# First raw-Bass version of a two-layer pre-norm GNN kernel: node tables, gather, edge MLP, sorted-free scatter-add, softmax-weighted graph convolution, hand-written semaphores

A Trainium2 kernel in raw Bass, reviewed for correctness before it was run.

## The reference

~~~python
import numpy as np
import jax
import jax.numpy as jnp
def _softmax(x, axis=-1):
    return jax.nn.softmax(x, axis=axis)
def _gelu(x):
    return jax.nn.gelu(x, approximate=True)
def _silu(x):
    return jax.nn.silu(x)
def _sigmoid(x):
    return jax.nn.sigmoid(x)
def _layernorm(x, axis=-1, eps=1e-05):
    m = jnp.mean(x, axis=axis, keepdims=True)
    v = jnp.var(x, axis=axis, keepdims=True)
    return (x - m) / jnp.sqrt(v + eps)
def _scatter_add(tgt, idx, src, axis=0):
    return tgt.at[idx].add(src)
def _segment_sum(src, seg, n):
    return jax.ops.segment_sum(src, seg, n)
kernel_name = 'mk_gnn_preln_d2_gnn_r32_623a99'
def setup_inputs(seed: int=0):
    np.random.seed(seed)
    _w = jnp.asarray
    def _rec_inputs():
        import jax
        import jax.numpy as jnp
        _gk = jax.random.key(seed)
        x = -0.000202 + 1 * jax.random.normal(jax.random.fold_in(_gk, 1), (3125, 64), jnp.float32)
        _s = jax.random.randint(jax.random.fold_in(_gk, 2), (50000,), 0, 3125, jnp.int32)
        _d = jax.random.randint(jax.random.fold_in(_gk, 3), (50000,), 0, 3125, jnp.int32)
        _loop = jnp.arange(3125, dtype=jnp.int32)
        src = jnp.concatenate([_s, _d, _loop])
        dst = jnp.concatenate([_d, _s, _loop])
        _o = jnp.argsort(dst, stable=True)
        src = src[_o]
        dst = dst[_o]
        edge_attr_64 = -8.16379e-05 + 0.999858 * jax.random.normal(jax.random.fold_in(_gk, 12), (103125, 64), jnp.float32)
        edge_weight = jax.random.uniform(jax.random.fold_in(_gk, 13), (103125,), jnp.float32, 0.0, 0.0625)
        return (x, src, dst, edge_attr_64, edge_weight)
    x, src, dst, edge_attr_64, edge_weight = _rec_inputs()
    def _L0_gnn_setup():
        import jax, jax.numpy as jnp
        import numpy as np
        N = 3125
        E = 50000
        DN = 64
        DE = 64
        def _w(k, shape):
            fan_in = shape[0]
            return jax.random.normal(k, shape, dtype=jnp.float32) / np.sqrt(fan_in)
        key = jax.random.key(seed)
        ks = jax.random.split(key, 12)
        x = jax.random.normal(ks[0], (N, DN), dtype=jnp.float32)
        e = jax.random.normal(ks[1], (E, DE), dtype=jnp.float32)
        senders = jax.random.randint(ks[2], (E,), 0, N)
        receivers = jax.random.randint(ks[3], (E,), 0, N)
        return {'x': x, 'e': e, 'senders': senders, 'receivers': receivers, 'We1': _w(ks[4], (DE + 2 * DN, DE)), 'be1': jnp.zeros((DE,), jnp.float32), 'We2': _w(ks[5], (DE, DE)), 'be2': jnp.zeros((DE,), jnp.float32), 'We3': _w(ks[6], (DE, DE)), 'be3': jnp.zeros((DE,), jnp.float32), 'Wn1': _w(ks[7], (DN + DE, DN)), 'bn1': jnp.zeros((DN,), jnp.float32), 'Wn2': _w(ks[8], (DN, DN)), 'bn2': jnp.zeros((DN,), jnp.float32), 'Wn3': _w(ks[9], (DN, DN)), 'bn3': jnp.zeros((DN,), jnp.float32)}
    _L0_gnn_all = _L0_gnn_setup()
    _L0_gnn_in = {k: v for k, v in _L0_gnn_all.items() if k in ('We1', 'be1', 'We2', 'be2', 'We3', 'be3', 'Wn1', 'bn1', 'Wn2', 'bn2', 'Wn3', 'bn3')}
    del _L0_gnn_all
    def _L1_gnn_setup():
        import jax, jax.numpy as jnp
        import numpy as np
        V = 3125
        C = 64
        D = 64
        W = 8
        DEG = 16
        E = V * DEG
        key = jax.random.key(seed)
        k = jax.random.split(key, 6)
        data = jax.random.normal(k[0], (V, C), dtype=jnp.float32)
        edge_src = jnp.repeat(jnp.arange(V, dtype=jnp.int32), DEG)
        edge_dst = jax.random.randint(k[1], (E,), 0, V, dtype=jnp.int32)
        edge_vals = jnp.full((E,), 1.0 / DEG, dtype=jnp.float32)
        var_u = 0.1 * jax.random.normal(k[2], (C, W), dtype=jnp.float32)
        var_c = 0.1 * jax.random.normal(k[3], (W,), dtype=jnp.float32)
        var_w = 0.1 * jax.random.normal(k[4], (W, C, D), dtype=jnp.float32)
        var_b = 0.1 * jax.random.normal(k[5], (D,), dtype=jnp.float32)
        return {'data': data, 'edge_src': edge_src, 'edge_dst': edge_dst, 'edge_vals': edge_vals, 'var_u': var_u, 'var_c': var_c, 'var_w': var_w, 'var_b': var_b}
    _L1_gnn_all = _L1_gnn_setup()
    _L1_gnn_in = {k: v for k, v in _L1_gnn_all.items() if k in ('var_u', 'var_c', 'var_w', 'var_b')}
    del _L1_gnn_all
    return {'x': x, 'src': src, 'dst': dst, 'edge_attr_64': edge_attr_64, 'edge_weight': edge_weight, 'L0_gnn_We1': _L0_gnn_in['We1'], 'L0_gnn_be1': _L0_gnn_in['be1'], 'L0_gnn_We2': _L0_gnn_in['We2'], 'L0_gnn_be2': _L0_gnn_in['be2'], 'L0_gnn_We3': _L0_gnn_in['We3'], 'L0_gnn_be3': _L0_gnn_in['be3'], 'L0_gnn_Wn1': _L0_gnn_in['Wn1'], 'L0_gnn_bn1': _L0_gnn_in['bn1'], 'L0_gnn_Wn2': _L0_gnn_in['Wn2'], 'L0_gnn_bn2': _L0_gnn_in['bn2'], 'L0_gnn_Wn3': _L0_gnn_in['Wn3'], 'L0_gnn_bn3': _L0_gnn_in['bn3'], 'L1_gnn_var_u': _L1_gnn_in['var_u'], 'L1_gnn_var_c': _L1_gnn_in['var_c'], 'L1_gnn_var_w': _L1_gnn_in['var_w'], 'L1_gnn_var_b': _L1_gnn_in['var_b']}
def reference(x, src, dst, edge_attr_64, edge_weight, L0_gnn_We1, L0_gnn_be1, L0_gnn_We2, L0_gnn_be2, L0_gnn_We3, L0_gnn_be3, L0_gnn_Wn1, L0_gnn_bn1, L0_gnn_Wn2, L0_gnn_bn2, L0_gnn_Wn3, L0_gnn_bn3, L1_gnn_var_u, L1_gnn_var_c, L1_gnn_var_w, L1_gnn_var_b):
    import jax
    import jax.numpy as jnp
    def _L0_gnn_ref(x, e, senders, receivers, We1, be1, We2, be2, We3, be3, Wn1, bn1, Wn2, bn2, Wn3, bn3):
        import jax, jax.numpy as jnp
        import numpy as np
        N = 3125
        E = 50000
        DN = 64
        DE = 64
        def _w(k, shape):
            fan_in = shape[0]
            return jax.random.normal(k, shape, dtype=jnp.float32) / np.sqrt(fan_in)
        h = jnp.concatenate([e, x[senders], x[receivers]], axis=-1)
        h = jax.nn.relu(h @ We1 + be1)
        h = jax.nn.relu(h @ We2 + be2)
        e_new = h @ We3 + be3
        agg = jax.ops.segment_sum(e_new, receivers, num_segments=N)
        g = jnp.concatenate([x, agg], axis=-1)
        g = jax.nn.relu(g @ Wn1 + bn1)
        g = jax.nn.relu(g @ Wn2 + bn2)
        x_new = g @ Wn3 + bn3
        return x_new
    def _L1_gnn_ref(data, edge_src, edge_dst, edge_vals, var_u, var_c, var_w, var_b):
        import jax, jax.numpy as jnp
        import numpy as np
        V = 3125
        C = 64
        D = 64
        W = 8
        DEG = 16
        E = V * DEG
        num_v = data.shape[0]
        x_u = data @ var_u
        x_v = data @ -var_u
        logits = x_u[edge_src] + x_v[edge_dst] + var_c
        q = jax.nn.softmax(logits, axis=-1)
        x_sep = data[edge_dst] * edge_vals[:, None]
        y = jnp.zeros((num_v, var_w.shape[-1]), dtype=data.dtype)
        for m in range(var_c.shape[0]):
            agg = jax.ops.segment_sum(q[:, m:m + 1] * x_sep, edge_src, num_segments=num_v)
            y = y + agg @ var_w[m]
        return y + var_b
    h = jnp.maximum(_layernorm(x, axis=-1), 0.0)
    x = x + _L0_gnn_ref(h, edge_attr_64, src, dst, L0_gnn_We1, L0_gnn_be1, L0_gnn_We2, L0_gnn_be2, L0_gnn_We3, L0_gnn_be3, L0_gnn_Wn1, L0_gnn_bn1, L0_gnn_Wn2, L0_gnn_bn2, L0_gnn_Wn3, L0_gnn_bn3)
    h = jnp.maximum(_layernorm(x, axis=-1), 0.0)
    x = x + _L1_gnn_ref(h, src, dst, edge_weight, L1_gnn_var_u, L1_gnn_var_c, L1_gnn_var_w, L1_gnn_var_b)
    return x
_drawn_inputs = setup_inputs
def setup_inputs(seed=0):
    import zlib
    import numpy as np
    out = dict(_drawn_inputs(seed))
    spreads = {'L0_gnn_be1': (0.0, 0.1),
     'L0_gnn_be2': (0.0, 0.1),
     'L0_gnn_be3': (0.0, 0.1),
     'L0_gnn_bn1': (0.0, 0.683),
     'L0_gnn_bn2': (0.0, 0.678),
     'L0_gnn_bn3': (0.0, 0.378)}
    factors = {'edge_weight': 8.0, 'L1_gnn_var_u': 8.0, 'L1_gnn_var_c': 8.0, 'L1_gnn_var_b': 2.732}
    for name, (base, spread) in spreads.items():
        noise = np.random.default_rng([zlib.crc32(name.encode()), seed]).standard_normal(out[name].shape)
        drawn = base * np.exp(spread * noise) if base else spread * noise
        out[name] = jnp.asarray(drawn.astype(out[name].dtype))
    for name, factor in factors.items():
        out[name] = (out[name] * factor).astype(out[name].dtype)
    return out
~~~

## The kernel

A first version; none has passed the check yet.

The kernel computes both residual graph layers on one core. It projects nodes once into DRAM tables, gathers rows per edge in groups of three 125-edge tiles, and merges duplicate destinations inside a tile with an equality-matrix matmul. It then accumulates into three DRAM sum tables with an indirect add. Biases ride on a constant-one row, and edge counts ride on a constant-one column so that the last edge matmul can move behind the segment sum. Five engine streams run double-buffered loops ordered by monotonic semaphores.

~~~python
from contextlib import ExitStack
import concourse.bass as bass
from concourse import mybir
F32 = mybir.dt.float32
I32 = mybir.dt.int32
ALU = mybir.AluOpType
ACT = mybir.ActivationFunctionType
AX_X = mybir.AxisListType.X
N = 3125
E = 103125
D = 64
M = 8
P = 125
NB = N // P
NT = E // P
TG = 3
NG = NT // TG
GE = TG * P
PAIRS = NG // 2
TRASH = N
ROWS = N + P
IC = 75
NIC = NT // IC
DC = D + 1
ZC = M * D + M
CB = 4
NCH = -(-NB // CB)
CW = CB * P
EPS = 1e-5
def chunk_blocks(c):
    return range(c * CB, min(NB, c * CB + CB))
def chunk_cols(c):
    return c * CW, min(N, c * CW + CW)
def build_gnn(nc, a, out):
    tA = nc.dram_tensor("table_src", (N, D), F32, kind="Internal").ap()
    tB = nc.dram_tensor("table_dst", (N, D), F32, kind="Internal").ap()
    tU = nc.dram_tensor("table_logit_src", (N, M), F32, kind="Internal").ap()
    tZ = nc.dram_tensor("table_value_dst", (N, ZC), F32, kind="Internal").ap()
    sum0 = [nc.dram_tensor(f"sum0_{q}", (ROWS, DC), F32, kind="Internal").ap() for q in range(TG)]
    sum1 = [nc.dram_tensor(f"sum1_{q}", (ROWS, D), F32, kind="Internal").ap() for q in range(TG)]
    with ExitStack() as ctx:
        def sb(name, shape, dt=F32):
            return ctx.enter_context(nc.sbuf_tensor(name, shape, dt))
        def sem(name):
            return ctx.enter_context(nc.semaphore(name))
        bank = [ctx.enter_context(nc.psum_tensor(f"bank{k}", [128, 512], F32)) for k in range(8)]
        ident = sb("ident", [128, 128])
        tri = sb("tri", [P, P])
        trash = sb("trash", [P, 1])
        w_ab = sb("w_ab", [DC, 2 * D])
        w_ex = sb("w_ex", [128, D])
        w2 = sb("w2", [DC, D])
        w3 = sb("w3", [DC, D])
        wn1h = sb("wn1h", [DC, D])
        wn1a = sb("wn1a", [D, D])
        wn2 = sb("wn2", [DC, D])
        wn3 = sb("wn3", [DC, D])
        w_z = sb("w_z", [D, M, D])
        w_u = sb("w_u", [DC, 2 * M])
        vb = sb("vb", [P, D])
        eps_col = sb("eps_col", [P, 1])
        raw = sb("raw", [IC, 3, NIC, P])
        rawi = sb("rawi", [IC, 2, NIC, P], I32)
        src_i = sb("src_i", [P, NT + 2 * TG], I32)
        dst_i = sb("dst_i", [P, NT + 2 * TG], I32)
        src_f = sb("src_f", [P, NT])
        dst_f = sb("dst_f", [P, NT])
        wgt = sb("wgt", [P, NT])
        x = sb("x", [P, NB, D])
        xc = sb("xc", [P, NB, D])
        h = sb("h", [P, NB, D])
        sq = sb("sq", [P, NB, D])
        st = sb("st", [P, 6, NB])
        hT = sb("hT", [DC, N])
        nT1 = sb("nT1", [DC, N])
        nT2 = sb("nT2", [DC, N])
        ab = sb("ab", [P, NB, 2 * D])
        sm = sb("sm", [P, TG, NB, DC])
        zero = sb("zero", [P, NB + 1, DC])
        zrow = sb("zrow", [P, 2, ZC])
        urow = sb("urow", [P, NB, M])
        X = sb("X", [P, 2, TG, 2 * D])
        Y = sb("Y", [P, 2, TG, D])
        XT = sb("XT", [128, 2, GE])
        H1 = sb("H1", [DC, 2, GE])
        H2 = sb("H2", [P, 2, TG, DC])
        KB = sb("KB", [P, 2, GE], I32)
        S = sb("S", [P, 2, TG, P])
        SL = sb("SL", [P, TG, P])
        dd = sb("dd", [P, 4, TG])
        C = sb("C", [P, 2, TG, DC])
        C1 = sb("C1", [P, 2, TG, D])
        slot_s = sb("slot_s", [P, 2, TG], I32)
        slot_d = sb("slot_d", [P, 2, TG], I32)
        slot_c = sb("slot_c", [P, 2, TG], I32)
        U = sb("U", [P, 2, TG, M])
        Z = sb("Z", [P, 2, TG, ZC])
        L = sb("L", [P, 2, TG, M])
        EX = sb("EX", [P, 2, TG, M])
        r4 = sb("r4", [P, 4, TG])
        weights_in = sem("weights_in")
        idx_in = sem("idx_in")
        x_in = sem("x_in")
        const_ready = sem("const_ready")
        pool_memset = sem("pool_memset")
        dve_step = sem("dve_step")
        act_step = sem("act_step")
        pe_step = sem("pe_step")
        zero_out = sem("zero_out")
        table_out = sem("table_out")
        z_out = [sem(f"z_out{k}") for k in range(2)]
        sums_in = sem("sums_in")
        y_out = sem("y_out")
        rows_in = [[sem(f"rows_in{l}_{j}") for j in range(2)] for l in range(2)]
        gat_a = [[[sem(f"gather{l}_a{j}{q}") for q in range(TG)] for j in range(2)] for l in range(2)]
        gat_b = [[[sem(f"gather{l}_b{j}{q}") for q in range(TG)] for j in range(2)] for l in range(2)]
        scat = [[sem(f"scatter{l}_{q}") for q in range(TG)] for l in range(2)]
        retired = [sem(f"retired{l}") for l in range(2)]
        pool_go = sem("pool_go")
        slots_ready = [sem(f"slots_ready{l}") for l in range(2)]
        dve_g = [sem(f"dve_group{l}") for l in range(2)]
        act_g = [sem(f"act_group{l}") for l in range(2)]
        pe_g = [sem(f"pe_group{l}") for l in range(2)]
        D0_S, D0_SL, D0_CNT, D0_ONE, D0_OFF, D0_MUL, D0_IDX, D0_SUM, D0_C, DVE0 = *range(1, 10), 9
        A0_XT, A0_H1, A0_H2, ACT0 = 1, 2, 3, 3
        P0_T, P0_H1, P0_H2, P0_C, PE0 = 1, 2, 3, 4, 4
        (D1_S, D1_SL, D1_CNT, D1_ONE, D1_OFF, D1_MUL, D1_IDX, D1_LOG, D1_MAX, D1_SUB, D1_SUM, D1_REC, D1_QS,
         D1_QW, D1_Z, D1_C, DVE1) = *range(1, 17), 16
        A1_EXP, ACT1 = 1, 1
        P1_C, PE1 = 1, 1
        class Steps:
            def __init__(self):
                self.n, self.at = 0, {}
            def add(self, *names):
                for name in names:
                    self.n += 1
                    self.at[name] = self.n
        dv, ac, pe_ = Steps(), Steps(), Steps()
        dv.add("rawf", "ones0", "ones1", "ones2", "onesH1", "onesH2", "neg_u", "pads", "padd")
        for k in range(6):
            dv.add(("turned", k), ("turned_f", k))
        dv.add("mean", "xc", "sq", "var", "rstd", "norm", "relu")
        for c in range(NCH):
            dv.add(("ab", c))
        dv.add("s01", "s012")
        for c in range(NCH):
            dv.add(("agg", c))
        for c in range(NCH):
            dv.add(("x1", c))
        dv.add("mean'", "xc'", "sq'", "var'", "rstd'", "norm'", "relu'")
        for b in range(NB):
            dv.add(("z", b), ("u", b))
        dv.add("y01", "y012", "yx", "y")
        ac.add("std")
        for c in range(NCH):
            ac.add(("hT", c))
        for c in range(NCH):
            ac.add(("sT", c))
        for c in range(NCH):
            ac.add(("g1", c))
        for c in range(NCH):
            ac.add(("g2", c))
        ac.add("std'")
        for c in range(NCH):
            ac.add(("h'T", c))
        for k in range(6):
            pe_.add(("turn", k))
        for c in range(NCH):
            pe_.add(("hT", c))
        for c in range(NCH):
            pe_.add(("ab", c))
        for c in range(NCH):
            pe_.add(("sT", c))
        for s in ("agg", "g1", "g2", "x1"):
            for c in range(NCH):
                pe_.add((s, c))
        for c in range(NCH):
            pe_.add(("h'T", c))
        for b in range(NB):
            pe_.add(("z", b))
        def done_dve(eng, name):
            eng.wait_ge(dve_step, dv.at[name])
        def done_act(eng, name):
            eng.wait_ge(act_step, ac.at[name])
        def done_pe(eng, name):
            eng.wait_ge(pe_step, pe_.at[name])
        edge_in = a["edge_attr_64"]
        nodes = "(b p) f -> p b f"
        WL = 19
        block = ctx.enter_context(nc.Block())
        @block.sync
        def _(sp):
            sp.dma_start(rawi[:, 0], a["src"].rearrange("(c q p) -> q c p", q=IC, p=P)).then_inc(idx_in, 16)
            sp.dma_start(rawi[:, 1], a["dst"].rearrange("(c q p) -> q c p", q=IC, p=P)).then_inc(idx_in, 16)
            sp.dma_start(raw[:, 2], a["edge_weight"].rearrange("(c q p) -> q c p", q=IC, p=P)).then_inc(idx_in, 16)
            sp.dma_start(x[:], a["x"].rearrange(nodes, p=P)).then_inc(x_in, 16)
            We1 = a["L0_gnn_We1"]
            loads = [
                (w_ex[0:D, :], We1[0:D, :]),
                (w_ab[0:D, 0:D], We1[D:2 * D, :]),
                (w_ab[0:D, D:2 * D], We1[2 * D:3 * D, :]),
                (w_ab[D:DC, 0:D], a["L0_gnn_be1"].unsqueeze(0)),
                (w2[0:D, :], a["L0_gnn_We2"]), (w2[D:DC, :], a["L0_gnn_be2"].unsqueeze(0)),
                (w3[0:D, :], a["L0_gnn_We3"]), (w3[D:DC, :], a["L0_gnn_be3"].unsqueeze(0)),
                (wn1h[0:D, :], a["L0_gnn_Wn1"][0:D, :]), (wn1h[D:DC, :], a["L0_gnn_bn1"].unsqueeze(0)),
                (wn1a[:], a["L0_gnn_Wn1"][D:2 * D, :]),
                (wn2[0:D, :], a["L0_gnn_Wn2"]), (wn2[D:DC, :], a["L0_gnn_bn2"].unsqueeze(0)),
                (wn3[0:D, :], a["L0_gnn_Wn3"]), (wn3[D:DC, :], a["L0_gnn_bn3"].unsqueeze(0)),
                (w_z[:], a["L1_gnn_var_w"].rearrange("m c d -> c m d")),
                (w_u[0:D, M:2 * M], a["L1_gnn_var_u"]), (w_u[D:DC, M:2 * M], a["L1_gnn_var_c"].unsqueeze(0)),
                (vb[:], a["L1_gnn_var_b"].partition_broadcast(P)),
            ]
            sp.wait_ge(pool_memset, 1)
            for dst, src in loads:
                sp.dma_start(dst, src).then_inc(weights_in, 16)
            for q in range(TG):
                sp.dma_start(sum0[q].rearrange(nodes, p=P), zero[:]).then_inc(zero_out, 16)
                sp.dma_start(sum1[q].rearrange(nodes, p=P), zero[:, :, 0:D]).then_inc(zero_out, 16)
            done_dve(sp, ("ab", NCH - 1))
            sp.dma_start(tA.rearrange(nodes, p=P), ab[:, :, 0:D]).then_inc(table_out, 16)
            sp.dma_start(tB.rearrange(nodes, p=P), ab[:, :, D:2 * D]).then_inc(table_out, 16)
            def rows0(i, j):
                g = 2 * i + j
                sp.wait_ge(pe_g[0], g * PE0 + P0_T)
                sp.wait_ge(dve_g[0], g * DVE0 + D0_S)
                sp.dma_start(X[:, j, :, 0:D], edge_in[bass.ds(g * GE, GE), :].rearrange("(q p) f -> p q f", p=P)
                             ).then_inc(rows_in[0][j], 16)
                sp.dma_start(KB[:, j, :], a["dst"][bass.ds(g * GE, GE)].partition_broadcast(P)
                             ).then_inc(rows_in[0][j], 16)
            with sp.Fori(0, PAIRS) as i:
                rows0(i, 0)
                rows0(i, 1)
            rows0(PAIRS, 0)
            for q in range(TG):
                sp.wait_ge(scat[0][q], 16 * NG)
            for q in range(TG):
                sp.dma_start(sm[:, q], sum0[q][0:N, :].rearrange(nodes, p=P)).then_inc(sums_in, 16)
            for b in range(NB):
                done_dve(sp, ("u", b))
                sp.dma_start(tZ[b * P:(b + 1) * P, :], zrow[:, b % 2, :]).then_inc(z_out[b % 2], 16)
            sp.dma_start(tU.rearrange(nodes, p=P), urow[:]).then_inc(table_out, 16)
            def rows1(i, j):
                g = 2 * i + j
                sp.wait_ge(dve_g[1], g * DVE1 + D1_S)
                sp.dma_start(KB[:, j, :], a["src"][bass.ds(g * GE, GE)].partition_broadcast(P)
                             ).then_inc(rows_in[1][j], 16)
            with sp.Fori(0, PAIRS) as i:
                rows1(i, 0)
                rows1(i, 1)
            rows1(PAIRS, 0)
            for q in range(TG):
                sp.wait_ge(scat[1][q], 16 * NG)
            for q in range(TG):
                sp.dma_start(sm[:, q, :, 0:D], sum1[q][0:N, :].rearrange(nodes, p=P)).then_inc(sums_in, 16)
            done_dve(sp, "y")
            sp.dma_start(out.rearrange(nodes, p=P), h[:]).then_inc(y_out, 16)
            sp.wait_ge(y_out, 16)
        @block.gpsimd
        def _(pool):
            pool.memset(w_ab[:], 0.0)
            pool.memset(w_u[:], 0.0)
            pool.memset(zero[:], 0.0).then_inc(pool_memset, 1)
            pool.memset(ident[:], 0.0).then_inc(const_ready, 1)
            pool.wait_ge(const_ready, 1)
            pool.affine_select(out=ident[:], in_=ident[:], compare_op=ALU.not_equal, fill=1.0, base=0,
                               pattern=[[-1, 128]], channel_multiplier=1).then_inc(const_ready, 1)
            pool.wait_ge(const_ready, 2)
            pool.memset(tri[:], 1.0).then_inc(const_ready, 1)
            pool.wait_ge(const_ready, 3)
            pool.affine_select(out=tri[:], in_=tri[:], compare_op=ALU.is_gt, fill=0.0, base=0,
                               pattern=[[-1, P]], channel_multiplier=1).then_inc(const_ready, 1)
            pool.iota(trash[:], [[0, 1]], base=TRASH, channel_multiplier=1,
                      allow_small_or_imprecise_dtypes=True).then_inc(const_ready, 1)
            def gathers(l, i, j):
                g = 2 * i + j
                pool.wait_ge(slots_ready[l], g + 1)
                pool.sem_inc(pool_go, 1)
                for q in range(TG):
                    to_a = X[:, j, q, D:2 * D] if l == 0 else U[:, j, q, :]
                    to_b = Y[:, j, q, :] if l == 0 else Z[:, j, q, :]
                    pool.indirect_dma_start(to_a, None, tA if l == 0 else tU,
                                            bass.IndirectOffsetOnAxis(ap=slot_s[:, j, q:q + 1], axis=0)
                                            ).then_inc(gat_a[l][j][q], 16)
                    pool.indirect_dma_start(to_b, None, tB if l == 0 else tZ,
                                            bass.IndirectOffsetOnAxis(ap=slot_d[:, j, q:q + 1], axis=0)
                                            ).then_inc(gat_b[l][j][q], 16)
            def scatters(l, i, j):
                g = 2 * i + j
                for q in range(TG):
                    pool.wait_ge(scat[l][q], 16 * g)
                    pool.sem_inc(retired[l], 1)
                pool.wait_ge(dve_g[l], g * (DVE0, DVE1)[l] + (D0_C, D1_C)[l] + 2 * (DVE0, DVE1)[l])
                pool.sem_inc(pool_go, 1)
                for q in range(TG):
                    pool.indirect_dma_start((sum0, sum1)[l][q],
                                            bass.IndirectOffsetOnAxis(ap=slot_c[:, j, q:q + 1], axis=0),
                                            (C, C1)[l][:, j, q, :], None, compute_op=ALU.add
                                            ).then_inc(scat[l][q], 16)
            for l in range(2):
                if l == 0:
                    pool.wait_ge(table_out, 32)
                    pool.wait_ge(zero_out, 16 * 2 * TG)
                else:
                    pool.wait_ge(table_out, 48)
                    pool.wait_ge(z_out[0], 16 * (NB - NB // 2))
                    pool.wait_ge(z_out[1], 16 * (NB // 2))
                gathers(l, 0, 0)
                with pool.Fori(0, PAIRS) as i:
                    gathers(l, i, 1)
                    scatters(l, i, 0)
                    gathers(l, i + 1, 0)
                    scatters(l, i, 1)
                scatters(l, PAIRS, 0)
        @block.scalar
        def _(act):
            def norm_std(name, var):
                done_dve(act, var)
                act.activation(st[:, 2], st[:, 1], ACT.Sqrt, bias=eps_col[:, 0:1], scale=1.0 / D).then_inc(act_step, 1)
            def slots(l, i, j):
                g = 2 * i + j
                act.copy(slot_s[:, j, :], src_i[:, bass.ds(g * TG, TG)])
                act.copy(slot_d[:, j, :], dst_i[:, bass.ds(g * TG, TG)]).then_inc(slots_ready[l], 1)
            norm_std("std", "var")
            for c in range(NCH):
                lo, hi = chunk_cols(c)
                done_pe(act, ("hT", c))
                act.copy(hT[0:D, lo:hi], bank[c % 2][0:D, 0:hi - lo]).then_inc(act_step, 1)
            def group0(i, j):
                g = 2 * i + j
                act.wait_ge(pe_g[0], (g + 2) * PE0 + P0_T)
                act.copy(XT[:, j, :], bank[j][:, 0:GE]).then_inc(act_g[0], 1)
                slots(0, i + 1, j)
                act.wait_ge(pe_g[0], (g + 2) * PE0 + P0_H1)
                act.activation(H1[0:D, j, :], bank[2 + j][0:D, 0:GE], ACT.Relu).then_inc(act_g[0], 1)
                act.wait_ge(pe_g[0], (g + 2) * PE0 + P0_H2)
                act.activation(H2[:, j, :, 0:D], bank[4 + j][0:P, 0:TG * D].rearrange("p (q f) -> p q f", q=TG),
                               ACT.Relu).then_inc(act_g[0], 1)
            act.sem_inc(act_g[0], 2 * ACT0)
            act.sem_inc(act_g[1], 2 * ACT1)
            done_dve(act, "padd")
            done_dve(act, ("turned_f", 5))
            slots(0, 0, 0)
            slots(0, 0, 1)
            with act.Fori(0, PAIRS) as i:
                group0(i, 0)
                group0(i, 1)
            group0(PAIRS, 0)
            for c in range(NCH):
                lo, hi = chunk_cols(c)
                done_pe(act, ("sT", c))
                act.copy(nT1[0:DC, lo:hi], bank[c % 2][0:DC, 0:hi - lo]).then_inc(act_step, 1)
            for s, to in (("g1", nT1), ("g2", nT2)):
                for c in range(NCH):
                    lo, hi = chunk_cols(c)
                    done_pe(act, (s, c))
                    act.activation(to[0:D, lo:hi], bank[c % 2][0:D, 0:hi - lo], ACT.Relu).then_inc(act_step, 1)
            norm_std("std'", "var'")
            for c in range(NCH):
                lo, hi = chunk_cols(c)
                done_pe(act, ("h'T", c))
                act.copy(hT[0:D, lo:hi], bank[c % 2][0:D, 0:hi - lo]).then_inc(act_step, 1)
            def group1(i, j):
                g = 2 * i + j
                act.wait_ge(dve_g[1], (g + 2) * DVE1 + D1_SUB)
                act.activation(EX[:, j], L[:, j], ACT.Exp).then_inc(act_g[1], 1)
                act.wait_ge(pe_g[1], (g + 2) * PE1 + P1_C)
                slots(1, i + 1, j)
            slots(1, 0, 0)
            slots(1, 0, 1)
            with act.Fori(0, PAIRS) as i:
                group1(i, 0)
                group1(i, 1)
            group1(PAIRS, 0)
        @block.vector
        def _(dve):
            def step(ins):
                ins.then_inc(dve_step, 1)
            def layer_norm(t):
                step(dve.tensor_reduce(st[:, 0], x[:], AX_X, ALU.add))
                done_dve(dve, "mean" + t)
                step(dve.scalar_tensor_tensor(out=xc[:], in0=st[:, 0].unsqueeze(2).to_broadcast([P, NB, D]),
                                              scalar=-1.0 / D, in1=x[:], op0=ALU.mult, op1=ALU.add))
                done_dve(dve, "xc" + t)
                step(dve.tensor_tensor(sq[:], xc[:], xc[:], ALU.mult))
                done_dve(dve, "sq" + t)
                step(dve.tensor_reduce(st[:, 1], sq[:], AX_X, ALU.add))
                done_act(dve, "std" + t)
                step(dve.reciprocal(st[:, 3], st[:, 2]))
                done_dve(dve, "rstd" + t)
                step(dve.tensor_tensor(h[:], xc[:], st[:, 3].unsqueeze(2).to_broadcast([P, NB, D]), ALU.mult))
                done_dve(dve, "norm" + t)
                step(dve.tensor_scalar(h[:], h[:], 0.0, None, ALU.max))
            dve.memset(eps_col[:], EPS)
            dve.wait_ge(idx_in, 48)
            step(dve.tensor_copy(raw[:, 0:2], rawi[:]))
            step(dve.memset(hT[D:DC, :], 1.0))
            step(dve.memset(nT1[D:DC, :], 1.0))
            step(dve.memset(nT2[D:DC, :], 1.0))
            step(dve.memset(H1[D:DC, :, :], 1.0))
            step(dve.memset(H2[:, :, :, D:DC], 1.0))
            dve.wait_ge(weights_in, 16 * WL)
            step(dve.tensor_scalar(w_u[0:D, 0:M], w_u[0:D, M:2 * M], -1.0, None, ALU.mult))
            step(dve.memset(src_i[:, NT:], 0))
            step(dve.memset(dst_i[:, NT:], 0))
            dve.wait_ge(const_ready, 2)
            dve.tensor_copy(w_ex[D:2 * D, :], ident[D:2 * D, D:2 * D]).then_inc(const_ready, 1)
            for k in range(6):
                what, half = k // 2, k % 2
                lo, hi = (0, 6 * IC) if half == 0 else (6 * IC, NT)
                done_pe(dve, ("turn", k))
                t = (src_i, dst_i, wgt)[what]
                tf = (src_f, dst_f, wgt)[what]
                step(dve.tensor_copy(t[:, lo:hi], bank[2 + k][0:P, 0:hi - lo]))
                if what == 2:
                    done_dve(dve, ("turned", k))
                step(dve.tensor_copy(tf[:, lo:hi], bank[2 + k][0:P, 0:hi - lo]))
            dve.wait_ge(x_in, 16)
            layer_norm("")
            for c in range(NCH):
                b = chunk_blocks(c)
                done_pe(dve, ("ab", c))
                step(dve.tensor_copy(ab[:, b[0]:b[-1] + 1, :],
                                     bank[c % 2][0:P, 0:len(b) * 2 * D].rearrange("p (b f) -> p b f", f=2 * D)))
            dve.sem_inc(dve_g[0], 2 * DVE0)
            dve.sem_inc(dve_g[1], 2 * DVE1)
            dve.wait_ge(const_ready, 6)
            def equal_rows(l, i, j, keys):
                g = 2 * i + j
                base, s = (g + 2) * (DVE0, DVE1)[l], dve_g[l]
                kf = keys[:, bass.ds(g * TG, TG)]
                dve.wait_ge(rows_in[l][j], (i + 1) * (32, 16)[l])
                dve.wait_ge(pe_g[l], (g + 1) * (PE0, PE1)[l])
                dve.tensor_tensor(S[:, j], KB[:, j, :].rearrange("p (q f) -> p q f", q=TG),
                                  kf.unsqueeze(2).to_broadcast([P, TG, P]), ALU.is_equal).then_inc(s, 1)
                dve.wait_ge(s, base + D0_S)
                dve.tensor_tensor(SL[:], S[:, j], tri[:].unsqueeze(1).to_broadcast([P, TG, P]),
                                  ALU.mult).then_inc(s, 1)
                dve.wait_ge(s, base + D0_SL)
                dve.tensor_reduce(dd[:, 0], SL[:], AX_X, ALU.add).then_inc(s, 1)
                dve.wait_ge(s, base + D0_CNT)
                dve.tensor_scalar(dd[:, 1], dd[:, 0], 1.0, None, ALU.min).then_inc(s, 1)
                dve.tensor_scalar(dd[:, 2], kf, -1.0, trash[:, 0:1], ALU.mult, ALU.add).then_inc(s, 1)
                dve.wait_ge(s, base + D0_OFF)
                dve.tensor_tensor(dd[:, 3], dd[:, 1], dd[:, 2], ALU.mult).then_inc(s, 1)
                dve.wait_ge(s, base + D0_MUL)
                dve.wait_ge(retired[l], TG * g)
                dve.tensor_tensor(slot_c[:, j, :], dd[:, 3], kf, ALU.add).then_inc(s, 1)
            def group0(i, j):
                g = 2 * i + j
                base = (g + 2) * DVE0
                equal_rows(0, i, j, dst_f)
                for q in range(TG):
                    dve.wait_ge(gat_a[0][j][q], (i + 1) * 16)
                    dve.wait_ge(gat_b[0][j][q], (i + 1) * 16)
                dve.tensor_tensor(X[:, j, :, D:2 * D], X[:, j, :, D:2 * D], Y[:, j], ALU.add).then_inc(dve_g[0], 1)
                dve.wait_ge(pe_g[0], (g + 2) * PE0 + P0_C)
                dve.tensor_copy(C[:, j], bank[6 + j][0:P, 0:TG * DC].rearrange("p (q f) -> p q f", q=TG)
                                ).then_inc(dve_g[0], 1)
            with dve.Fori(0, PAIRS) as i:
                group0(i, 0)
                group0(i, 1)
            group0(PAIRS, 0)
            dve.wait_ge(sums_in, 16 * TG)
            step(dve.tensor_tensor(sm[:, 0], sm[:, 0], sm[:, 1], ALU.add))
            done_dve(dve, "s01")
            step(dve.tensor_tensor(sm[:, 0], sm[:, 0], sm[:, 2], ALU.add))
            for c in range(NCH):
                lo, hi = chunk_cols(c)
                done_pe(dve, ("agg", c))
                step(dve.tensor_copy(nT2[0:D, lo:hi], bank[2 + c % 2][0:D, 0:hi - lo]))
            for c in range(NCH):
                b = chunk_blocks(c)
                done_pe(dve, ("x1", c))
                step(dve.tensor_tensor(x[:, b[0]:b[-1] + 1, :], x[:, b[0]:b[-1] + 1, :],
                                       bank[4 + c % 2][0:P, 0:len(b) * D].rearrange("p (b f) -> p b f", f=D), ALU.add))
            done_dve(dve, ("x1", NCH - 1))
            layer_norm("'")
            for b in range(NB):
                done_pe(dve, ("z", b))
                if b >= 2:
                    dve.wait_ge(z_out[b % 2], 16 * (b // 2))
                step(dve.tensor_copy(zrow[:, b % 2, 0:M * D], bank[2 * (b % 2)][0:P, :]))
                dve.tensor_copy(urow[:, b, :], bank[2 * (b % 2) + 1][0:P, M:2 * M])
                step(dve.tensor_copy(zrow[:, b % 2, M * D:], bank[2 * (b % 2) + 1][0:P, 0:M]))
            def group1(i, j):
                g = 2 * i + j
                base, s = (g + 2) * DVE1, dve_g[1]
                equal_rows(1, i, j, src_f)
                for q in range(TG):
                    dve.wait_ge(gat_a[1][j][q], (i + 1) * 16)
                    dve.wait_ge(gat_b[1][j][q], (i + 1) * 16)
                dve.tensor_tensor(L[:, j], U[:, j], Z[:, j, :, M * D:], ALU.add).then_inc(s, 1)
                dve.wait_ge(s, base + D1_LOG)
                dve.tensor_reduce(r4[:, 0], L[:, j], AX_X, ALU.max).then_inc(s, 1)
                dve.wait_ge(s, base + D1_MAX)
                dve.tensor_tensor(L[:, j], L[:, j], r4[:, 0].unsqueeze(2).to_broadcast([P, TG, M]),
                                  ALU.subtract).then_inc(s, 1)
                dve.wait_ge(act_g[1], (g + 2) * ACT1 + A1_EXP)
                dve.tensor_reduce(r4[:, 1], EX[:, j], AX_X, ALU.add).then_inc(s, 1)
                dve.wait_ge(s, base + D1_SUM)
                dve.reciprocal(r4[:, 2], r4[:, 1]).then_inc(s, 1)
                dve.wait_ge(s, base + D1_REC)
                dve.tensor_tensor(r4[:, 3], r4[:, 2], wgt[:, bass.ds(g * TG, TG)], ALU.mult).then_inc(s, 1)
                dve.wait_ge(s, base + D1_QS)
                dve.tensor_tensor(EX[:, j], EX[:, j], r4[:, 3].unsqueeze(2).to_broadcast([P, TG, M]),
                                  ALU.mult).then_inc(s, 1)
                dve.wait_ge(s, base + D1_QW)
                for q in range(TG):
                    zq = Z[:, j, q, 0:M * D].rearrange("p (m f) -> p m f", m=M)
                    last = dve.tensor_tensor(zq, zq, EX[:, j, q].unsqueeze(2).to_broadcast([P, M, D]), ALU.mult)
                last.then_inc(s, 1)
                dve.wait_ge(pe_g[1], (g + 2) * PE1 + P1_C)
                dve.tensor_copy(C1[:, j], bank[6 + j][0:P, 0:TG * D].rearrange("p (q f) -> p q f", q=TG)
                                ).then_inc(s, 1)
            with dve.Fori(0, PAIRS) as i:
                group1(i, 0)
                group1(i, 1)
            group1(PAIRS, 0)
            dve.wait_ge(sums_in, 32 * TG)
            step(dve.tensor_tensor(h[:], sm[:, 0, :, 0:D], sm[:, 1, :, 0:D], ALU.add))
            done_dve(dve, "y01")
            step(dve.tensor_tensor(h[:], h[:], sm[:, 2, :, 0:D], ALU.add))
            done_dve(dve, "y012")
            step(dve.tensor_tensor(h[:], h[:], vb[:].unsqueeze(1).to_broadcast([P, NB, D]), ALU.add))
            done_dve(dve, "yx")
            step(dve.tensor_tensor(h[:], h[:], x[:], ALU.add))
        @block.tensor
        def _(pe):
            def turn_nodes(name, from_, width, act_name):
                for c in range(NCH):
                    if c >= 2:
                        done_act(pe, (act_name, c - 2))
                    for n, b in enumerate(chunk_blocks(c)):
                        last = pe.transpose(bank[c % 2][0:width, n * P:(n + 1) * P], from_(b), ident[0:P, 0:P])
                    last.then_inc(pe_step, 1)
            pe.wait_ge(const_ready, 2)
            done_dve(pe, "rawf")
            for k in range(6):
                what, half = k // 2, k % 2
                for n, c in enumerate(range(0, 6) if half == 0 else range(6, NIC)):
                    last = pe.transpose(bank[2 + k][0:P, n * IC:(n + 1) * IC], raw[:, what, c, :], ident[0:IC, 0:IC])
                last.then_inc(pe_step, 1)
            done_dve(pe, "relu")
            turn_nodes("hT", lambda b: h[:, b, :], D, "hT")
            done_act(pe, ("hT", NCH - 1))
            for c in range(NCH):
                if c >= 2:
                    done_dve(pe, ("ab", c - 2))
                for n, b in enumerate(chunk_blocks(c)):
                    last = pe.matmul(bank[c % 2][0:P, n * 2 * D:(n + 1) * 2 * D], hT[:, b * P:(b + 1) * P], w_ab[:],
                                     start=True, stop=True)
                last.then_inc(pe_step, 1)
            done_dve(pe, ("ab", NCH - 1))
            pe.sem_inc(pe_g[0], 2 * PE0)
            pe.sem_inc(pe_g[1], 2 * PE1)
            def group0(i, j):
                g = 2 * i + j
                pe.wait_ge(rows_in[0][j], (i + 1) * 32)
                pe.wait_ge(dve_g[0], (g + 2) * DVE0 + D0_SUM)
                for q in range(TG):
                    last = pe.transpose(bank[j][:, q * P:(q + 1) * P], X[:, j, q, :], ident[0:P, 0:P])
                last.then_inc(pe_g[0], 1)
                pe.wait_ge(act_g[0], (g + 2) * ACT0 + A0_XT)
                pe.matmul(bank[2 + j][0:D, 0:GE], w_ex[:], XT[:, j, :], start=True, stop=True).then_inc(pe_g[0], 1)
                pe.wait_ge(act_g[0], (g + 2) * ACT0 + A0_H1)
                for q in range(TG):
                    last = pe.matmul(bank[4 + j][0:P, q * D:(q + 1) * D], H1[:, j, q * P:(q + 1) * P], w2[:],
                                     start=True, stop=True)
                last.then_inc(pe_g[0], 1)
                pe.wait_ge(act_g[0], (g + 2) * ACT0 + A0_H2)
                for q in range(TG):
                    last = pe.matmul(bank[6 + j][0:P, q * DC:(q + 1) * DC], S[:, j, q, :], H2[:, j, q, :],
                                     start=True, stop=True)
                last.then_inc(pe_g[0], 1)
            with pe.Fori(0, PAIRS) as i:
                group0(i, 0)
                group0(i, 1)
            group0(PAIRS, 0)
            done_dve(pe, "s012")
            turn_nodes("sT", lambda b: sm[:, 0, b, :], DC, "sT")
            done_act(pe, ("sT", NCH - 1))
            for c in range(NCH):
                lo, hi = chunk_cols(c)
                if c >= 2:
                    done_dve(pe, ("agg", c - 2))
                pe.matmul(bank[2 + c % 2][0:D, 0:hi - lo], w3[:], nT1[:, lo:hi], start=True, stop=True
                          ).then_inc(pe_step, 1)
            done_dve(pe, ("agg", NCH - 1))
            for c in range(NCH):
                lo, hi = chunk_cols(c)
                if c >= 2:
                    done_act(pe, ("g1", c - 2))
                pe.matmul(bank[c % 2][0:D, 0:hi - lo], wn1h[:], hT[:, lo:hi], start=True, stop=False)
                pe.matmul(bank[c % 2][0:D, 0:hi - lo], wn1a[:], nT2[0:D, lo:hi], start=False, stop=True
                          ).then_inc(pe_step, 1)
            done_act(pe, ("g1", NCH - 1))
            for c in range(NCH):
                lo, hi = chunk_cols(c)
                if c >= 2:
                    done_act(pe, ("g2", c - 2))
                pe.matmul(bank[c % 2][0:D, 0:hi - lo], wn2[:], nT1[:, lo:hi], start=True, stop=True
                          ).then_inc(pe_step, 1)
            done_act(pe, ("g2", NCH - 1))
            for c in range(NCH):
                if c >= 2:
                    done_dve(pe, ("x1", c - 2))
                for n, b in enumerate(chunk_blocks(c)):
                    last = pe.matmul(bank[4 + c % 2][0:P, n * D:(n + 1) * D], nT2[:, b * P:(b + 1) * P], wn3[:],
                                     start=True, stop=True)
                last.then_inc(pe_step, 1)
            done_dve(pe, "relu'")
            turn_nodes("h'T", lambda b: h[:, b, :], D, "h'T")
            done_act(pe, ("h'T", NCH - 1))
            for b in range(NB):
                if b >= 2:
                    done_dve(pe, ("u", b - 2))
                pe.matmul(bank[2 * (b % 2)][0:P, :], hT[0:D, b * P:(b + 1) * P],
                          w_z[:].rearrange("c m d -> c (m d)"), start=True, stop=True)
                pe.matmul(bank[2 * (b % 2) + 1][0:P, 0:2 * M], hT[:, b * P:(b + 1) * P], w_u[:],
                          start=True, stop=True).then_inc(pe_step, 1)
            done_dve(pe, ("u", NB - 1))
            def group1(i, j):
                g = 2 * i + j
                pe.wait_ge(dve_g[1], (g + 2) * DVE1 + D1_Z)
                for q in range(TG):
                    for m in range(M):
                        last = pe.matmul(bank[6 + j][0:P, q * D:(q + 1) * D], S[:, j, q, :],
                                         Z[:, j, q, m * D:(m + 1) * D], start=(m == 0), stop=(m == M - 1))
                last.then_inc(pe_g[1], 1)
            with pe.Fori(0, PAIRS) as i:
                group1(i, 0)
                group1(i, 1)
            group1(PAIRS, 0)
NAMES = ["x", "src", "dst", "edge_attr_64", "edge_weight", "L0_gnn_We1", "L0_gnn_be1", "L0_gnn_We2", "L0_gnn_be2",
         "L0_gnn_We3", "L0_gnn_be3", "L0_gnn_Wn1", "L0_gnn_bn1", "L0_gnn_Wn2", "L0_gnn_bn2", "L0_gnn_Wn3",
         "L0_gnn_bn3", "L1_gnn_var_u", "L1_gnn_var_c", "L1_gnn_var_w", "L1_gnn_var_b"]
def kernel(**inputs):
    import numpy as _np
    import concourse.bacc as _bacc
    from concourse import mybir as _mybir
    from concourse.bass_utils import run_bass_kernel_spmd as _run
    nc = _bacc.Bacc("TRN2", target_bir_lowering=False, num_devices=1)
    arrays, aps = {}, {}
    for name in NAMES:
        v = _np.ascontiguousarray(inputs[name])
        arrays[f"in_{name}"] = v
        aps[name] = nc.dram_tensor(f"in_{name}", v.shape, _mybir.dt.from_np(v.dtype), kind="ExternalInput").ap()
    out = nc.dram_tensor("out_0", (N, D), _mybir.dt.float32, kind="ExternalOutput").ap()
    build_gnn(nc, aps, out)
    r = _run(nc, [arrays], core_ids=[0])
    return r.results[0]["out_0"]
~~~

## The check

The check is the build for the chip, then a run in the instruction-level simulator with its race detector on. The run must end, and the outputs must be finite and agree with the reference within bounds. The ways it can end:

A. it passes
B. a data race: two accesses to the same memory (SBUF, PSUM or DRAM) that nothing orders, a PSUM bank conflict among them
C. a semaphore race: a wait that different increments can meet, or an increment or clear that is not ordered with a wait and can change what the wait sees
D. deadlock or hang: instructions wait on each other for ever, whether the build finds the cycle, the simulator stops, or the run times out
E. NaN or inf turns up in an output or on the way
F. wrong values: finite, but they differ from the reference by more than the check allows
G. a read of memory that was never written or still holds another tile's data, or an access out of bounds
H. the build refuses the kernel: no space, an operand or instruction that the hardware rules do not allow, or a check of the builder such as low-precision accumulation
I. the chip stops the program with an error

## The review, before the run

**Space and counts.** SBUF comes to about 193 KB per partition, the eight PSUM banks are fully used, and there are about 59 semaphores; all fit. `WL = 19` matches the load list. The step tables match the order of increments on DVE, ACT and PE.

**Group loops.**
- The groups number 275, as 137 pairs plus one. The last slot prefetches read columns 825 to 830, which `pads` and `padd` zero.
- `rows0` waits for PE's transpose and DVE's equality of group g-2, so X, KB and `rows_in` are safe.
- `retired >= TG*g` means that scatters up to g-2 have landed, so `slot_c`, C and C1 are free to rewrite.
- Gathers for g+2 follow `slots_ready`, which ACT raises after PE has finished with the gathered rows of group g.
- Bank `6+j` is rewritten only after `D0_SUM` or `D1_Z` of g, which implies the copy-out of g-2.
- No cycle was found: Pool issues gathers(g) and raises `retired` before it waits for DVE's group g-1.

**DRAM.** Each `scat[l][q]` guards its own table and is awaited before the next add. Trash rows `3125+p` are unique within a DMA and stay below 3250. `zero_out` waits for all six fills.

**PSUM.** Each accumulation over `m` finishes before the next `start` in that bank. Reuse of banks 0-5 between phases is closed by `done_act` or `done_dve`.

**Semaphores with several sources.** Nearly every semaphore has one engine behind it, or DMAs awaited only at their total. The exception is `const_ready`.
- Pool raises it five times and waits in between: `pool.memset(tri[:], 1.0).then_inc(const_ready, 1)`, then `pool.wait_ge(const_ready, 3)`.
- DVE raises it too: `dve.tensor_copy(w_ex[D:2 * D, :], ident[D:2 * D, D:2 * D]).then_inc(const_ready, 1)`.
- That copy is ordered only after count 2, `idx_in` and `weights_in`. The weight DMAs start after `pool_memset`, which precedes all the `tri` work.
- Nothing therefore places DVE's increment after the `tri` memset. Count 3 can come from DVE, and `affine_select` could then start on `tri` before its memset is known to be complete.
- Likely timing puts DVE last, because 19 weight loads come first, but that is not an order. DVE's own `wait_ge(const_ready, 6)` is sound because it needs all six increments.

**Values.** The layer norm, index transposes, logits (`-u` by dst, `u` plus `c` by src) and softmax all agree with the reference. The ones row of `nT1` does not survive.
- `act.copy(nT1[0:DC, lo:hi], ...)` in the `sT` phase overwrites row 64 with the edge counts. The `w3` matmul needs that, because it multiplies `be3` by the count.
- ACT's `g1` then rewrites only `to[0:D]`, and no second memset restores row 64.
- The next matmul uses `wn2[:]` against `nT1[:, lo:hi]`, so `bn2` is multiplied by the in-degree, about 33, instead of 1.
- With `bn2` drawn at spread 0.678, pre-activations move by roughly 20. The output is wrong if the run reaches the comparison.
- `nT2` keeps its ones row, because both of its writers stop at row D.

**Uninitialised reads and NaN.** The zero memsets of `w_ab` and `w_u`, and the ones in hT, H1 and H2, are ordered before their readers. The row maximum is subtracted before Exp, and the variance has eps.

**Build.** Mixing int32 and fp32 in `is_equal` and in the DVE copies looks legal, as values stay below 2^24. Matmul widths are at most 512.

**Least trusted.** The shared `const_ready` is trusted least, then row 64 of `nT1`. The value fault is certain, but it shows only at the final comparison. The semaphore fault sits in the prologue, and the race detector can report it earlier. The remaining doubt is whether the detector objects when the actual timing was benign.

Chances: A 2%, B 3%, C 54%, D 2%, E 1%, F 34%, G 1%, H 3%, I 0%.

Forecast: C.

## The result

The version failed with a semaphore race.

~~~text
SemaphoreRace: DVE (I-777) increments semaphore 103:const_ready from 5 to 6 and is not ordered after Pool (I-252)'s wait for it >= 3, which can be met by Pool (I-250) (incremented it to 3) and also by this update: on hardware the wait may pass after either.
~~~

## The repair

A later version passed the same check. Against the failing version:

~~~diff
--- before.py
+++ after.py
@@ -72,6 +72,7 @@
         sq = sb("sq", [P, NB, D])
         st = sb("st", [P, 6, NB])
         hT = sb("hT", [DC, N])
+        sT = sb("sT", [DC, N])
         nT1 = sb("nT1", [DC, N])
         nT2 = sb("nT2", [DC, N])
         ab = sb("ab", [P, NB, 2 * D])
@@ -136,7 +137,7 @@
                     self.n += 1
                     self.at[name] = self.n
         dv, ac, pe_ = Steps(), Steps(), Steps()
-        dv.add("rawf", "ones0", "ones1", "ones2", "onesH1", "onesH2", "neg_u", "pads", "padd")
+        dv.add("rawf", "ones0", "ones1", "ones2", "onesH1", "onesH2", "neg_u", "pads", "padd", "w_ex")
         for k in range(6):
             dv.add(("turned", k), ("turned_f", k))
         dv.add("mean", "xc", "sq", "var", "rstd", "norm", "relu")
@@ -348,7 +349,7 @@
             for c in range(NCH):
                 lo, hi = chunk_cols(c)
                 done_pe(act, ("sT", c))
-                act.copy(nT1[0:DC, lo:hi], bank[c % 2][0:DC, 0:hi - lo]).then_inc(act_step, 1)
+                act.copy(sT[:, lo:hi], bank[c % 2][0:DC, 0:hi - lo]).then_inc(act_step, 1)
             for s, to in (("g1", nT1), ("g2", nT2)):
                 for c in range(NCH):
                     lo, hi = chunk_cols(c)
@@ -403,7 +404,7 @@
             step(dve.memset(src_i[:, NT:], 0))
             step(dve.memset(dst_i[:, NT:], 0))
             dve.wait_ge(const_ready, 2)
-            dve.tensor_copy(w_ex[D:2 * D, :], ident[D:2 * D, D:2 * D]).then_inc(const_ready, 1)
+            step(dve.tensor_copy(w_ex[D:2 * D, :], ident[D:2 * D, D:2 * D]))
             for k in range(6):
                 what, half = k // 2, k % 2
                 lo, hi = (0, 6 * IC) if half == 0 else (6 * IC, NT)
@@ -423,7 +424,7 @@
                                      bank[c % 2][0:P, 0:len(b) * 2 * D].rearrange("p (b f) -> p b f", f=2 * D)))
             dve.sem_inc(dve_g[0], 2 * DVE0)
             dve.sem_inc(dve_g[1], 2 * DVE1)
-            dve.wait_ge(const_ready, 6)
+            dve.wait_ge(const_ready, 5)
             def equal_rows(l, i, j, keys):
                 g = 2 * i + j
                 base, s = (g + 2) * (DVE0, DVE1)[l], dve_g[l]
@@ -583,7 +584,7 @@
                 lo, hi = chunk_cols(c)
                 if c >= 2:
                     done_dve(pe, ("agg", c - 2))
-                pe.matmul(bank[2 + c % 2][0:D, 0:hi - lo], w3[:], nT1[:, lo:hi], start=True, stop=True
+                pe.matmul(bank[2 + c % 2][0:D, 0:hi - lo], w3[:], sT[:, lo:hi], start=True, stop=True
                           ).then_inc(pe_step, 1)
             done_dve(pe, ("agg", NCH - 1))
             for c in range(NCH):
~~~

## Which parts matter

Each of these was run through the same check:

- only the part of the repair at lines 406 to 406 (from `dve.tensor_copy(w_ex[D:2 * D, :], ident[D:2 * D, D:2 * D]).then_inc(co`) of the failing version: failed with a data race ("RaceCondition: Single-core race (core 0) / WRITE(wgt) without proper synchronization with prior op WRITE(wgt) which is DVE instruction #20, but this WRITE is only synchronized with DVE instructions through #19. / Prior Instruction I-791 : DVE TensorCopy wait:S[pe_step]>=5 out=[dt.float32@wgt_set:[[825, 125], [1, 450]]] in=[dt.float32@bank6_set:[[512, 125], [1, 450]]]  update:S[dve_step]++1")
- the repair without its part at lines 139 to 139 (from `dv.add("rawf", "ones0", "ones1", "ones2", "onesH1", "onesH2", "neg_u",`) of the failing version: failed with a data race ("RaceCondition: Single-core race (core 0) / WRITE(wgt) without proper synchronization with prior op WRITE(wgt) which is DVE instruction #20, but this WRITE is only synchronized with DVE instructions through #19. / Prior Instruction I-791 : DVE TensorCopy wait:S[pe_step]>=5 out=[dt.float32@wgt_set:[[825, 125], [1, 450]]] in=[dt.float32@bank6_set:[[512, 125], [1, 450]]]  update:S[dve_step]++1")
- the repair without its part at lines 351 to 351 (from `act.copy(nT1[0:DC, lo:hi], bank[c % 2][0:DC, 0:hi - lo]).then_inc(act_`) of the failing version: read memory that it had not written, or went out of bounds ("RuntimeError: Attempt to read data for sbuf tensor sT (id: 34) accessed memory that's uninitialized")
- the repair without its part at lines 426 to 426 (from `dve.wait_ge(const_ready, 6)`) of the failing version: deadlocked ("DeadlockException: Deadlock detected! / simulate(): machine quiescent with 12 timeline(s) still parked — deadlock: /   core 0 I-1471: parked on DeviceAcquire { device: Engine { engine: PE, component: WAIT_STAGE }, role: OTHER, parts: DeviceParts { mask: 65535, mode: 0 } }")
- the repair without its part at lines 586 to 586 (from `pe.matmul(bank[2 + c % 2][0:D, 0:hi - lo], w3[:], nT1[:, lo:hi], start`) of the failing version: read memory that it had not written, or went out of bounds ("RuntimeError: Attempt to read data for sbuf tensor nT1 (id: 35) accessed memory that's partially uninitialized")
- only the part of the repair at lines 75 to 75 (from `nT1 = sb("nT1", [DC, N])`) of the failing version: failed with a semaphore race, as before

## Why

**The fault.** `const_ready` is raised by two engines, and one wait on it sits where either can satisfy it. Pool raises it five times in its prologue:

- the `ident` memset (1) and the `ident` `affine_select` (2);
- `pool.memset(tri[:], 1.0).then_inc(const_ready, 1)` (3);
- the `tri` `affine_select` (4) and the `trash` iota (5).

Between the third and fourth stands `pool.wait_ge(const_ready, 3)`, meant to say that the `tri` memset has finished.

DVE raises the same semaphore with `dve.tensor_copy(w_ex[D:2 * D, :], ident[D:2 * D, D:2 * D]).then_inc(const_ready, 1)`. That copy waits for `const_ready` 2, for `idx_in` and for `weights_in`. None of these comes after the `tri` memset: the weight loads are released by `pool_memset`, which Pool raises before all `ident` and `tri` work. Once the count is 2, the next increment may be Pool's memset or DVE's copy, and either makes it 3.

The tool's message says this. In the simulated run DVE moved the count from 5 to 6, so the timing was harmless, but no chain of waits puts that update after Pool's wait for 3. The other waits are sound. DVE's update needs 2 first, so it cannot meet a wait for 1 or 2, and DVE's own wait for 6 needs every increment.

**The lines that remove it.** Three parts belong together.

- Line 406 becomes `step(dve.tensor_copy(w_ex[D:2 * D, :], ident[D:2 * D, D:2 * D]))`. DVE now raises `dve_step`, which only DVE increments, and `const_ready` belongs to Pool alone.
- Line 139 adds `"w_ex"` to the DVE step table. Without it every later name stands one too low. The wait for `("turned", 4)` asks for 18, while that copy raises the count to 19. The second write of `wgt` then does not wait for the first, which is the printed race on `wgt`: "DVE instruction #20" against "only synchronized with DVE instructions through #19". The run with line 406 alone and the run without line 139 both failed this way.
- Line 426 lowers DVE's wait from 6 to 5. With 6 left in place only Pool's five increments exist. DVE parks there, ahead of its group loop, and the engines that need its groups stop behind it. The run without this part deadlocked.

This is a cure, not a silencing. Readers of `w_ex` stay ordered: PE passes `done_dve(pe, ("ab", NCH - 1))`, a later value of `dve_step`, before its group loop.

**The unrelated lines.** The buffer `sT` and the parts at 351 and 586 have nothing to do with the semaphore. Adding the `sT` line alone left the semaphore race as it was. These lines repair a second fault. The aggregate copy `act.copy(nT1[0:DC, lo:hi], ...)` put the edge counts in row 64 of `nT1`, which the `wn2` matmul later needs as ones for `bn2`. Removing 351 or 586 alone from the repair only leaves a reader on a buffer that is not fully written. Both of those runs contain the three semaphore parts and stopped on an uninitialised read, not on the semaphore.

**Not settled.** The three semaphore parts without `sT` were not run; by the code they would leave wrong values. Making DVE wait for `const_ready` 5 before its copy, and keeping 6 later, would also order the update after Pool's wait; not run.

## On a chip

The early pass is possible on a chip, since by the code no other wait holds Pool's `affine_select` until the `tri` memset has completed, and a wait cannot tell whose increment met it. Whether `tri` would come out wrong is not shown: the Trainium skill's page "GPSIMD Engine Reference" warns of stale reads between Pool instructions for partitions that a different core wrote, while here each core would reread its own. DVE's wait for all 19 weight loads before its copy also makes the bad timing unlikely, though nothing rules it out.

## The review in hindsight

The review was right in letter and cause. The deciding step was listing who raises `const_ready` and asking what precedes DVE's update: "Nothing therefore places DVE's increment after the `tri` memset. Count 3 can come from DVE". It also refused to take likely timing as an order, and the tool objected although DVE came last in the run, moving the count from 5 to 6.

It rightly cleared DVE's wait for 6 as needing all increments. It placed the semaphore fault ahead of the value fault in row 64 of `nT1`, and the semaphore race is what the check reported. The repair adds `sT` for that second fault, which agrees with the review, though no run printed wrong values. There is no real flaw in the chain that led to the forecast.

## What to carry to other kernels

For each semaphore, list every engine that raises it, and for each wait ask which subsets of increments can reach the value. A harmless order in the simulated run does not help: the detector asks for an enforced order, such as a chain of waits. When an increment moves to another semaphore, change the old totals and the step table of the new one in the same edit; here leaving out the first gave a deadlock and leaving out the second a data race.
